# A change to a kernel

A Trainium2 kernel in Tile for eight cores. Each change is traced through the code before it is run; then its result is given, and at the end why.

## The inputs

From the reference program:

~~~python
kernel_name = 'mk_adj_resnorm_d1_adj_r2_cd0312'
_drawn_inputs = setup_float32
def setup_float32(seed: int=0):
    np.random.seed(seed)
    _w = jnp.asarray
    def _rec_inputs():
        import jax
        import jax.numpy as jnp
        _gk = jax.random.key(0)
        x = -0.000929 + 1 * jax.random.normal(jax.random.fold_in(_gk, 1), (2048, 256), jnp.float32)
        _a = jax.random.bernoulli(jax.random.fold_in(_gk, 2), 0.00390625, (2048, 2048))
        _af = _a.astype(jnp.float32)
        _af = _af * jax.random.uniform(jax.random.fold_in(_gk, 3), (2048, 2048), jnp.float32, 0.05, 5.22011)
        adj = _af
        return (x, adj)
    x, adj = _rec_inputs()
    def _L0_gnn_setup():
        import jax, jax.numpy as jnp
        import numpy as np
        N = 1024
        HID = 256
        H = 8
        key = jax.random.key(0)
        ks = jax.random.split(key, 8)
        x = jax.random.normal(ks[0], (N, HID), dtype=jnp.float32)
        sp = jax.random.normal(ks[1], (N, N), dtype=jnp.float32)
        zero_mask = jax.random.uniform(ks[2], (N, N)) < 0.2
        spatial_encoding = jnp.where(zero_mask, 0.0, sp)
        edge_encoding = jax.random.normal(ks[3], (N, N), dtype=jnp.float32)
        s = 1.0 / np.sqrt(HID)
        Wq = jax.random.normal(ks[4], (HID, HID * H), dtype=jnp.float32) * s
        Wk = jax.random.normal(ks[5], (HID, HID * H), dtype=jnp.float32) * s
        Wv = jax.random.normal(ks[6], (HID, HID * H), dtype=jnp.float32) * s
        Wout = jax.random.normal(ks[7], (HID * H, HID), dtype=jnp.float32) * (1.0 / np.sqrt(HID * H))
        return {'x': x, 'spatial_encoding': spatial_encoding, 'edge_encoding': edge_encoding, 'Wq': Wq, 'Wk': Wk, 'Wv': Wv, 'Wout': Wout}
    _L0_gnn_all = _L0_gnn_setup()
    _L0_gnn_in = {k: v for k, v in _L0_gnn_all.items() if k in ('Wq', 'Wk', 'Wv', 'Wout')}
    del _L0_gnn_all
    return {'x': x, 'adj': adj, 'L0_gnn_Wq': _L0_gnn_in['Wq'], 'L0_gnn_Wk': _L0_gnn_in['Wk'], 'L0_gnn_Wv': _L0_gnn_in['Wv'], 'L0_gnn_Wout': _L0_gnn_in['Wout']}
def setup_float32(seed=0):
    import zlib
    import numpy as np
    out = dict(_drawn_inputs(seed))
    spreads = {}
    factors = {}
    for name, (base, spread) in spreads.items():
        noise = np.random.default_rng([zlib.crc32(name.encode()), seed]).standard_normal(out[name].shape)
        drawn = base * np.exp(spread * noise) if base else spread * noise
        out[name] = jnp.asarray(drawn.astype(out[name].dtype))
    for name, factor in factors.items():
        out[name] = (out[name] * factor).astype(out[name].dtype)
    return out
def setup_inputs():
    return {k: jnp.asarray(v).astype(jnp.bfloat16) for k, v in setup_float32(0).items()}
~~~

## The kernel

This version passes the check below.

~~~python
from contextlib import ExitStack
from concourse import mybir
from concourse.masks import make_identity
CORES = ("core_a", "core_b", "hbm")
BF = mybir.dt.bfloat16
F32 = mybir.dt.float32
ALU = mybir.AluOpType
ACTF = mybir.ActivationFunctionType
AX = mybir.AxisListType
PE = mybir.EngineType.PE
DVE = mybir.EngineType.DVE
ACT = mybir.EngineType.Activation
def input_shard_spec():
    return {
        "x": (CORES, None),
        "adj": (CORES, None),
        "L0_gnn_Wout": (CORES, None),
    }
def kernel(tc, ins, outs):
    nc = tc.nc
    x, adj = ins["x"], ins["adj"]
    wq, wk, wv, wout = (ins["L0_gnn_W" + n] for n in ("q", "k", "v", "out"))
    out = outs[0]
    BLOCKS = [(0, 0, 4), (1, 0, 4), (2, 0, 4), (3, 0, 3), (3, 3, 1)]
    NB = 4
    with ExitStack() as st:
        const = st.enter_context(tc.sbuf_pool(name="const", bufs=1))
        work = st.enter_context(tc.sbuf_pool(name="work", bufs=2))
        loop = st.enter_context(tc.sbuf_pool(name="loop", bufs=4))
        ps = st.enter_context(tc.psum_pool(name="ps", bufs=4))
        pacc = st.enter_context(tc.psum_pool(name="pacc", bufs=1))
        st.enter_context(tc.manual_schedule(engines={PE, ACT, DVE}))
        nc.scalar.preload_act_table_set("natural_log_exp_and_others")
        ident = const.tile([128, 128], BF, name="ident")
        make_identity(nc, ident[:])
        xs = const.tile([128, 2, 256], BF, name="xs")
        nc.sync.dma_start(out=xs[:], in_=x.rearrange("(h p) k -> p h k", p=128))
        W = {n: const.tile([128, 2, 2048], BF, name="w" + n) for n in "kqv"}
        wdram = {"k": wk, "q": wq, "v": wv}
        def load_w(n, half):
            cols = slice(half * 1024, half * 1024 + 1024)
            nc.sync.dma_start(out=W[n][:, :, cols], in_=wdram[n].rearrange("(h p) c -> p h c", p=128)[:, :, cols])
        adjt = [const.tile([128, 2048], BF, name=f"adj{t}") for t in range(2)]
        load_w("k", 0)
        nc.sync.dma_start(out=adjt[0][:], in_=adj[0:128, :])
        load_w("k", 1)
        load_w("q", 0)
        load_w("q", 1)
        nc.sync.dma_start(out=adjt[1][:], in_=adj[128:256, :])
        load_w("v", 0)
        load_w("v", 1)
        wo = const.tile([128, 2, 256], BF, name="wo")
        nc.sync.dma_start(out=wo[:], in_=wout.rearrange("(h p) k -> p h k", p=128))
        xl = const.tile([64, NB, 256], BF, name="xl")
        nc.sync.dma_start(out=xl[:], in_=x.rearrange("(b w) k -> w b k", w=64))
        x16 = const.tile([16, 256], BF, name="x16")
        nc.sync.dma_start(out=x16[:], in_=x[240:256, :])
        zw = const.tile([128, 512], BF, name="zw")
        nc.vector.memset(zw[:], 0.0)
        eps = const.tile([128, 1], F32, name="eps")
        nc.vector.memset(eps[:], 1e-5)
        warm = ps.tile([128, 512], F32, name="warm", tag="s")
        for _ in range(8):
            nc.tensor.matmul(warm[:], zw[:, 0:128], zw[:], start=True, stop=True)
        sel = const.tile([128, 4, 64], BF, name="sel")
        nc.gpsimd.memset(sel[:], 0.0)
        s16 = const.tile([128, 16], BF, name="s16")
        with nc.allow_low_precision(reason="exact 0/1"):
            nc.vector.tensor_reduce(
                out=s16[:], in_=ident[:].rearrange("k (R p) -> k p R", p=16), axis=AX.X, op=ALU.add
            )
        for s in range(4):
            nc.gpsimd.tensor_copy(sel[:, s, 16 * s : 16 * s + 16], s16[:])
        xT = const.tile([128, 2, 256], BF, name="xT")
        pt = ps.tile([128, 2, 256], BF, name="pt", tag="s")
        for kc in range(2):
            for h in range(2):
                nc.tensor.transpose(pt[:, kc, h * 128 : h * 128 + 128], xs[:, h, kc * 128 : kc * 128 + 128], ident[:])
        nc.scalar.copy(xT[:], pt[:])
        wsend = const.tile([128, NB, 16, 64], BF, name="wsend")
        every = const.tile([128, NB, 8, 16, 64], BF, name="every")
        psend = W["k"][:].rearrange("p a (b d) -> p (a b) d", d=256)
        precv = const.tile([128, 16, 256], BF, name="precv")
        frecv = const.tile([128, 8, 256], BF, name="frecv")
        ysend = W["q"][0:64, 0, 0:1024].rearrange("p (b d) -> p b d", b=NB)
        yall = const.tile([64, NB, 8, 256], BF, name="yall")
        xres = const.tile([128, 256], BF, name="xres")
        QT = const.tile([128, 2, 16, 8, 16], BF, name="QT")
        KT = const.tile([128, 2, 8, 256], BF, name="KT")
        VT = const.tile([128, 2, 8, 256], BF, name="VT")
        V = const.tile([128, 16, 257], BF, name="V")
        nc.gpsimd.memset(V[:, :, 256:257], 1.0)
        wn, tts, nms = {}, {}, {}
        def gate_dve(t):
            tt = tts[t] = work.tile([128, 2048], BF, name="tt")
            nc.vector.tensor_scalar(tt[:], adjt[t][:], 0.0, -1.0e30, ALU.is_equal, ALU.mult)
            yield
            nc.vector.tensor_tensor(tt[:], tt[:], adjt[t][:], ALU.add)
            yield
            m1 = work.tile([128, 1024], BF, name="m1")
            nc.vector.tensor_tensor(m1[:], tt[:, 0:1024], tt[:, 1024:2048], ALU.max)
            nc.vector.tensor_tensor(m1[:, 0:512], m1[:, 0:512], m1[:, 512:1024], ALU.max)
            yield
            nc.vector.tensor_tensor(m1[:, 0:256], m1[:, 0:256], m1[:, 256:512], ALU.max)
            mx = work.tile([128, 1], F32, name="mx")
            nc.vector.tensor_reduce(out=mx[:], in_=m1[:, 0:256], axis=AX.X, op=ALU.max)
            nm = nms[t] = work.tile([128, 1], F32, name="nm")
            nc.vector.tensor_scalar(nm[:], mx[:], -5.0e5, -2.0, ALU.max, ALU.mult)
            yield
        def gate_exp(t):
            wn[t] = work.tile([128, 8, 256], BF, name="wn")
            nc.scalar.activation(
                out=wn[t][:], in_=tts[t][:].rearrange("n (r j) -> n j r", j=8), func=ACTF.Exp, bias=nms[t][:],
                scale=2.0,
            )
        def gate_transpose(t, g):
            pt = ps.tile([128, 8, 128], BF, name="ptw", tag="s")
            for c in range(8):
                mc = 8 * g + c
                nc.tensor.transpose(pt[:, c, :], wn[t][:, mc // 2, (mc % 2) * 128 : (mc % 2) * 128 + 128], ident[:])
            dst = wsend[:, 2 * t : 2 * t + 2, 8 * g : 8 * g + 8, :].rearrange("p b c w -> p c b w")
            src = pt[:].rearrange("p c (b w) -> p c b w", b=2)
            if g == 0:
                nc.vector.tensor_copy(dst, src)
            else:
                nc.scalar.copy(dst, src)
        def project(n, j, on_act):
            pp = ps.tile([128, 2, 256], F32, name="pp", tag="s")
            for dc in range(2):
                for kc in range(2):
                    nc.tensor.matmul(
                        pp[:, dc, :], W[n][:, kc, j * 256 + dc * 128 : j * 256 + dc * 128 + 128], xT[:, kc, :],
                        start=(kc == 0), stop=(kc == 1),
                    )
            if n == "q":
                dst = QT[:].rearrange("d c B R (l j) -> d c R B l j", j=8)[:, :, :, :, :, j]
                src = pp[:].rearrange("d c (R B l) -> d c R B l", R=8, B=16)
                nc.scalar.copy(dst[:, 0], src[:, 0])
                nc.vector.tensor_copy(dst[:, 1], src[:, 1])
            else:
                dst = (KT if n == "k" else VT)[:, :, j, :]
                if on_act:
                    nc.scalar.copy(dst, pp[:])
                else:
                    nc.vector.tensor_copy(dst, pp[:])
        def project_v2(mp):
            pp = ps.tile([128, 2, 256], F32, name="pv", tag="s")
            for h in range(2):
                for dc in range(2):
                    nc.tensor.matmul(
                        pp[:, h, :], VT[:, dc, mp, h * 128 : h * 128 + 128], wo[:, dc, :],
                        start=(dc == 0), stop=(dc == 1),
                    )
            if mp % 2:
                nc.scalar.copy(V[:, 2 * mp : 2 * mp + 2, 0:256], pp[:])
            else:
                nc.vector.tensor_copy(V[:, 2 * mp : 2 * mp + 2, 0:256], pp[:])
        with tc.collective(
            replica_groups=[list(range(8))], shared_outs=[every[:], precv[:], yall[:], frecv[:], xres[:]], sems=14
        ) as cc:
            sems = list(cc.sems)
            def send(out_ap, in_ap, acquire, **kw):
                sem = sems.pop(0)
                inc = cc.remote_dma_broadcast_einops(out_ap, in_ap, remote_sem=sem, **kw)
                cc.wait_inc(sem, inc, acquire=[acquire])
            def gather_w(b):
                send(
                    every[:, b].rearrange("p R c n -> p R (c n)"), wsend[:, b].rearrange("p c n -> p (c n)"),
                    every[:, b], repeat="R p e -> S p R e",
                )
            def layernorm(y, rows, dst):
                stt = work.tile([128, 6], F32, name="stt")
                nc.vector.bn_stats(stt[0:rows], y)
                mv = work.tile([128, 2], F32, name="mv")
                nc.vector.bn_aggr(mv[0:rows], stt[0:rows])
                yield
                ri = work.tile([128, 1], F32, name="ri")
                nc.scalar.activation(out=ri[0:rows], in_=mv[0:rows, 1:2], func=ACTF.Ln, bias=eps[0:rows], scale=1.0)
                nc.scalar.activation(out=ri[0:rows], in_=ri[0:rows], func=ACTF.Exp, scale=-0.5)
                yield
                nc.vector.tensor_scalar(dst, y, mv[0:rows, 0:1], ri[0:rows], ALU.subtract, ALU.mult)
            for j in range(8):
                project("k", j, True)
            for _ in gate_dve(0):
                pass
            gate_exp(0)
            for j in range(4):
                project("q", j, True)
            gate_transpose(0, 0)
            gate_transpose(0, 1)
            gather_w(0)
            gather_w(1)
            for j in range(4, 8):
                project("q", j, True)
            g1 = gate_dve(1)
            for j in range(8):
                project("v", j, j % 2 == 1)
                if j % 2 == 1:
                    next(g1)
            for mp in range(8):
                project_v2(mp)
                if mp == 2:
                    gate_exp(1)
            items = []
            for bi, (b, s0, ns) in enumerate(BLOCKS):
                per = 512 // (128 * ns) if ns in (1, 2, 4) else 1
                for m0 in range(0, 16, per):
                    items.append((bi, list(range(m0, m0 + per))))
            es, ptiles, accs = {}, {}, {}
            def scores(k):
                bi, mcs = items[k]
                b, s0, ns = BLOCKS[bi]
                n = 128 * ns
                sp = ps.tile([128, len(mcs), n], F32, name="sp", tag="s")
                for i, mc in enumerate(mcs):
                    for dc in range(2):
                        nc.tensor.matmul(
                            sp[:, i, :], KT[:, dc, mc // 2, (mc % 2) * 128 : (mc % 2) * 128 + 128],
                            QT[:, dc, 4 * b + s0 : 4 * b + s0 + ns].rearrange("d B R q -> d (B R q)"),
                            start=(dc == 0), stop=(dc == 1),
                        )
                e = es[k] = loop.tile([128, len(mcs), n], BF, name="e")
                nc.scalar.activation(out=e[:], in_=sp[:], func=ACTF.Exp, scale=1.0 / 16.0)
            def gate(k):
                bi, mcs = items[k]
                b, s0, ns = BLOCKS[bi]
                e = es.pop(k)
                p = ptiles[k] = loop.tile([128, len(mcs), ns, 8, 16], BF, name="p")
                if ns > 1:
                    for i, mc in enumerate(mcs):
                        nc.vector.tensor_tensor(
                            p[:, i], e[:, i].rearrange("m (s R q) -> m s R q", s=ns, R=8),
                            every[:, b, :, mc, 16 * s0 : 16 * (s0 + ns)].rearrange("m R (s q) -> m s R q", s=ns),
                            ALU.mult,
                        )
                else:
                    nc.vector.tensor_tensor(
                        p[:, :, 0], e[:].rearrange("m c (R q) -> m c R q", R=8),
                        every[:, b, :, mcs[0] : mcs[-1] + 1, 16 * s0 : 16 * s0 + 16].rearrange("m R c q -> m c R q"),
                        ALU.mult,
                    )
            def attend(k):
                bi, mcs = items[k]
                b, s0, ns = BLOCKS[bi]
                p = ptiles.pop(k)
                if mcs[0] == 0:
                    for s in range(ns):
                        accs[bi, s] = pacc.tile([128, 257], F32, name=f"acc{s0 + s}")
                for i, mc in enumerate(mcs):
                    for s in range(ns):
                        nc.tensor.matmul(
                            accs[bi, s][:], p[:, i, s].rearrange("m R q -> m (R q)"), V[:, mc, :],
                            start=(mc == 0), stop=(mc == 15),
                        )
            def finish(bi):
                b, s0, ns = BLOCKS[bi]
                B0 = 4 * b + s0
                rr = work.tile([128, 4], F32, name="rr")
                for s in range(ns):
                    nc.vector.tensor_scalar(rr[:, s : s + 1], accs[bi, s][:, 256:257], 1e-30, None, ALU.max)
                    nc.vector.reciprocal(rr[:, s : s + 1], rr[:, s : s + 1])
                    if s % 2 == 1:
                        for s_ in (s, s - 1):
                            dst, src = psend[:, B0 + s_, :], accs[bi, s_][:, 0:256]
                            if s_ % 2:
                                nc.scalar.activation(out=dst, in_=src, func=ACTF.Copy, scale=rr[:, s_ : s_ + 1])
                            else:
                                nc.vector.tensor_scalar(dst, src, rr[:, s_ : s_ + 1], None, ALU.mult)
                if ns % 2:
                    s = ns - 1
                    nc.vector.tensor_scalar(
                        psend[:, B0 + s, :], accs[bi, s][:, 0:256], rr[:, s : s + 1], None, ALU.mult
                    )
                if bi < len(BLOCKS) - 1:
                    send(
                        precv[:, B0 : B0 + ns].rearrange("p s d -> p (s d)"),
                        psend[:, B0 : B0 + ns].rearrange("p s d -> p (s d)"),
                        precv[:, B0 : B0 + ns], rearrange="R (S p) e -> S (R p) e",
                    )
                else:
                    send(frecv[:], psend[:, B0, :], frecv[:], repeat="R p f -> S p R f")
            def reduce_own(bi):
                b, s0, ns = BLOCKS[bi]
                rows = 16 * ns
                rs = ps.tile([64, 256], F32, name="rs", tag="s")
                for s in range(ns):
                    nc.tensor.matmul(
                        rs[:], sel[:, s, :], precv[:, 4 * b + s0 + s, :], start=(s == 0), stop=(s == ns - 1)
                    )
                yield
                y = work.tile([64, 256], F32, name="y")
                nc.vector.tensor_tensor(y[0:rows], rs[0:rows], xl[0:rows, b, :], ALU.add)
                yield from layernorm(y[0:rows], rows, ysend[0:rows, b, :])
                send(
                    yall[0:rows, b], ysend[0:rows, b, :], yall[0:rows, b], repeat="R p f -> S p R f",
                )
                nc.sync.dma_start(
                    out=out.rearrange("(R b w) d -> b w R d", R=8, b=NB)[b, 0:rows], in_=yall[0:rows, b]
                )
                yield
            LA = 3
            last_of, first_of = {}, {}
            for k, (bi, _) in enumerate(items):
                first_of.setdefault(bi, k)
                last_of[bi] = k
            for k in range(LA):
                scores(k)
                gate(k)
            side = None
            for k in range(len(items)):
                bi = items[k][0]
                if k + LA < len(items):
                    scores(k + LA)
                if k == last_of[bi]:
                    attend(k)
                    finish(bi)
                    if k + LA < len(items):
                        gate(k + LA)
                else:
                    if k + LA < len(items):
                        gate(k + LA)
                    attend(k)
                if k in (3, 4):
                    gate_transpose(1, k - 3)
                    if k == 4:
                        gather_w(2)
                        gather_w(3)
                        send(xres[:], x16[:], xres[:], repeat="R q d -> S (R q) d")
                if 1 <= bi < 4 and k - first_of[bi] == 6:
                    side = reduce_own(bi - 1)
                if side is not None:
                    next(side, None)
            for _ in reduce_own(3):
                pass
            fs = ps.tile([128, 256], F32, name="fs", tag="s")
            for r in range(8):
                nc.tensor.matmul(fs[:], ident[:], frecv[:, r, :], start=(r == 0), stop=(r == 7))
            y = work.tile([128, 256], F32, name="yf")
            nc.vector.tensor_tensor(y[:], fs[:], xres[:], ALU.add)
            yo = const.tile([128, 256], BF, name="yo")
            for _ in layernorm(y[:], 128, yo[:]):
                pass
            for R in range(8):
                eng = nc.sync if R % 2 else nc.scalar
                eng.dma_start(out=out[256 * R + 240 : 256 * R + 256, :], in_=yo[16 * R : 16 * R + 16, :])
~~~

## The check

Each version is built for the chip and then run in the instruction-level simulator with its race detector on. The run must end, and the outputs must be finite and agree with the reference within bounds. A version can fail by a data race, a semaphore race, a deadlock, NaN or inf, wrong values, a read of memory that it has not written, or a refusal by the build. The simulator fills memory that was never written with NaN and refuses most reads of bytes that still belong to an earlier tile. Tile gives a tile its slot at its first write; tiles of one tag take their slots in the order in which the code first writes them, while other ready work may be reordered; a deadlock over slots is found when the kernel is built.

## Change 1, to the kernel above

~~~diff
--- before.py
+++ after.py
@@ -26,22 +26,24 @@
     with ExitStack() as st:
         const = st.enter_context(tc.sbuf_pool(name="const", bufs=1))
         work = st.enter_context(tc.sbuf_pool(name="work", bufs=2))
-        loop = st.enter_context(tc.sbuf_pool(name="loop", bufs=4))
         ps = st.enter_context(tc.psum_pool(name="ps", bufs=4))
         pacc = st.enter_context(tc.psum_pool(name="pacc", bufs=1))
+        early_stack = ExitStack()
+        early = early_stack.enter_context(tc.sbuf_pool(name="early", bufs=1))
         st.enter_context(tc.manual_schedule(engines={PE, ACT, DVE}))
         nc.scalar.preload_act_table_set("natural_log_exp_and_others")
         ident = const.tile([128, 128], BF, name="ident")
         make_identity(nc, ident[:])
-        xs = const.tile([128, 2, 256], BF, name="xs")
+        xs = early.tile([128, 2, 256], BF, name="xs")
         nc.sync.dma_start(out=xs[:], in_=x.rearrange("(h p) k -> p h k", p=128))
-        W = {n: const.tile([128, 2, 2048], BF, name="w" + n) for n in "kqv"}
+        W = {n: early.tile([128, 2, 2048], BF, name="w" + n) for n in "kqv"}
         wdram = {"k": wk, "q": wq, "v": wv}
-        def load_w(n, half):
-            cols = slice(half * 1024, half * 1024 + 1024)
+        def load_w(n, half, lo=0, hi=1024):
+            cols = slice(half * 1024 + lo, half * 1024 + hi)
             nc.sync.dma_start(out=W[n][:, :, cols], in_=wdram[n].rearrange("(h p) c -> p h c", p=128)[:, :, cols])
-        adjt = [const.tile([128, 2048], BF, name=f"adj{t}") for t in range(2)]
-        load_w("k", 0)
+        adjt = [early.tile([128, 2048], BF, name=f"adj{t}") for t in range(2)]
+        load_w("k", 0, 0, 512)
+        load_w("k", 0, 512, 1024)
         nc.sync.dma_start(out=adjt[0][:], in_=adj[0:128, :])
         load_w("k", 1)
         load_w("q", 0)
@@ -49,18 +51,18 @@
         nc.sync.dma_start(out=adjt[1][:], in_=adj[128:256, :])
         load_w("v", 0)
         load_w("v", 1)
-        wo = const.tile([128, 2, 256], BF, name="wo")
+        wo = early.tile([128, 2, 256], BF, name="wo")
         nc.sync.dma_start(out=wo[:], in_=wout.rearrange("(h p) k -> p h k", p=128))
         xl = const.tile([64, NB, 256], BF, name="xl")
         nc.sync.dma_start(out=xl[:], in_=x.rearrange("(b w) k -> w b k", w=64))
         x16 = const.tile([16, 256], BF, name="x16")
         nc.sync.dma_start(out=x16[:], in_=x[240:256, :])
-        zw = const.tile([128, 512], BF, name="zw")
+        zw = early.tile([128, 512], BF, name="zw")
         nc.vector.memset(zw[:], 0.0)
         eps = const.tile([128, 1], F32, name="eps")
         nc.vector.memset(eps[:], 1e-5)
         warm = ps.tile([128, 512], F32, name="warm", tag="s")
-        for _ in range(8):
+        for _ in range(7):
             nc.tensor.matmul(warm[:], zw[:, 0:128], zw[:], start=True, stop=True)
         sel = const.tile([128, 4, 64], BF, name="sel")
         nc.gpsimd.memset(sel[:], 0.0)
@@ -76,29 +78,29 @@
         for kc in range(2):
             for h in range(2):
                 nc.tensor.transpose(pt[:, kc, h * 128 : h * 128 + 128], xs[:, h, kc * 128 : kc * 128 + 128], ident[:])
-        nc.scalar.copy(xT[:], pt[:])
+        nc.scalar.copy(xT[:, 0], pt[:, 0])
+        nc.vector.tensor_copy(xT[:, 1], pt[:, 1])
         wsend = const.tile([128, NB, 16, 64], BF, name="wsend")
         every = const.tile([128, NB, 8, 16, 64], BF, name="every")
-        psend = W["k"][:].rearrange("p a (b d) -> p (a b) d", d=256)
-        precv = const.tile([128, 16, 256], BF, name="precv")
+        precv = const.tile([64, 3, 8, 256], BF, name="precv")
+        precv3 = const.tile([128, 3, 256], BF, name="precv3")
         frecv = const.tile([128, 8, 256], BF, name="frecv")
-        ysend = W["q"][0:64, 0, 0:1024].rearrange("p (b d) -> p b d", b=NB)
         yall = const.tile([64, NB, 8, 256], BF, name="yall")
         xres = const.tile([128, 256], BF, name="xres")
         QT = const.tile([128, 2, 16, 8, 16], BF, name="QT")
         KT = const.tile([128, 2, 8, 256], BF, name="KT")
-        VT = const.tile([128, 2, 8, 256], BF, name="VT")
+        VT = early.tile([128, 2, 8, 256], BF, name="VT")
         V = const.tile([128, 16, 257], BF, name="V")
         nc.gpsimd.memset(V[:, :, 256:257], 1.0)
-        wn, tts, nms = {}, {}, {}
+        wn, nms = {}, {}
         def gate_dve(t):
-            tt = tts[t] = work.tile([128, 2048], BF, name="tt")
+            tt = early.tile([128, 2048], BF, name="tt")
             nc.vector.tensor_scalar(tt[:], adjt[t][:], 0.0, -1.0e30, ALU.is_equal, ALU.mult)
             yield
-            nc.vector.tensor_tensor(tt[:], tt[:], adjt[t][:], ALU.add)
+            nc.vector.tensor_tensor(adjt[t][:], tt[:], adjt[t][:], ALU.add)
             yield
-            m1 = work.tile([128, 1024], BF, name="m1")
-            nc.vector.tensor_tensor(m1[:], tt[:, 0:1024], tt[:, 1024:2048], ALU.max)
+            m1 = tt
+            nc.vector.tensor_tensor(m1[:, 0:1024], adjt[t][:, 0:1024], adjt[t][:, 1024:2048], ALU.max)
             nc.vector.tensor_tensor(m1[:, 0:512], m1[:, 0:512], m1[:, 512:1024], ALU.max)
             yield
             nc.vector.tensor_tensor(m1[:, 0:256], m1[:, 0:256], m1[:, 256:512], ALU.max)
@@ -110,7 +112,7 @@
         def gate_exp(t):
             wn[t] = work.tile([128, 8, 256], BF, name="wn")
             nc.scalar.activation(
-                out=wn[t][:], in_=tts[t][:].rearrange("n (r j) -> n j r", j=8), func=ACTF.Exp, bias=nms[t][:],
+                out=wn[t][:], in_=adjt[t][:].rearrange("n (r j) -> n j r", j=8), func=ACTF.Exp, bias=nms[t][:],
                 scale=2.0,
             )
         def gate_transpose(t, g):
@@ -124,8 +126,14 @@
                 nc.vector.tensor_copy(dst, src)
             else:
                 nc.scalar.copy(dst, src)
+        banks = {"n": 0}
+        def bank(shape):
+            banks["n"] += 1
+            if banks["n"] % 2:
+                return ps.tile(shape, F32, name="pp", tag="s")
+            return pacc.tile(shape, F32, name="pa", tag=f"acc{banks['n'] // 2 % 4}")
         def project(n, j, on_act):
-            pp = ps.tile([128, 2, 256], F32, name="pp", tag="s")
+            pp = bank([128, 2, 256])
             for dc in range(2):
                 for kc in range(2):
                     nc.tensor.matmul(
@@ -144,7 +152,7 @@
                 else:
                     nc.vector.tensor_copy(dst, pp[:])
         def project_v2(mp):
-            pp = ps.tile([128, 2, 256], F32, name="pv", tag="s")
+            pp = bank([128, 2, 256])
             for h in range(2):
                 for dc in range(2):
                     nc.tensor.matmul(
@@ -156,7 +164,7 @@
             else:
                 nc.vector.tensor_copy(V[:, 2 * mp : 2 * mp + 2, 0:256], pp[:])
         with tc.collective(
-            replica_groups=[list(range(8))], shared_outs=[every[:], precv[:], yall[:], frecv[:], xres[:]], sems=14
+            replica_groups=[list(range(8))], shared_outs=[every[:], precv[:], precv3[:], yall[:], frecv[:], xres[:]], sems=14
         ) as cc:
             sems = list(cc.sems)
             def send(out_ap, in_ap, acquire, **kw):
@@ -201,6 +209,11 @@
                 project_v2(mp)
                 if mp == 2:
                     gate_exp(1)
+            early_stack.close()
+            loop = st.enter_context(tc.sbuf_pool(name="loop", bufs=6, reuse_waits="tile"))
+            late = st.enter_context(tc.sbuf_pool(name="late", bufs=1, reuse_waits="tile"))
+            psend = late.tile([128, 16, 256], BF, name="psend")
+            ysend = late.tile([64, NB, 256], BF, name="ysend")
             items = []
             for bi, (b, s0, ns) in enumerate(BLOCKS):
                 per = 512 // (128 * ns) if ns in (1, 2, 4) else 1
@@ -258,39 +271,27 @@
                 rr = work.tile([128, 4], F32, name="rr")
                 for s in range(ns):
                     nc.vector.tensor_scalar(rr[:, s : s + 1], accs[bi, s][:, 256:257], 1e-30, None, ALU.max)
-                    nc.vector.reciprocal(rr[:, s : s + 1], rr[:, s : s + 1])
-                    if s % 2 == 1:
-                        for s_ in (s, s - 1):
-                            dst, src = psend[:, B0 + s_, :], accs[bi, s_][:, 0:256]
-                            if s_ % 2:
-                                nc.scalar.activation(out=dst, in_=src, func=ACTF.Copy, scale=rr[:, s_ : s_ + 1])
-                            else:
-                                nc.vector.tensor_scalar(dst, src, rr[:, s_ : s_ + 1], None, ALU.mult)
-                if ns % 2:
-                    s = ns - 1
-                    nc.vector.tensor_scalar(
-                        psend[:, B0 + s, :], accs[bi, s][:, 0:256], rr[:, s : s + 1], None, ALU.mult
-                    )
-                if bi < len(BLOCKS) - 1:
+                nc.vector.reciprocal(rr[:, 0:ns], rr[:, 0:ns])
+                for s in range(ns):
+                    dst, src = psend[:, B0 + s, :], accs[bi, s][:, 0:256]
+                    if s % 2:
+                        nc.scalar.activation(out=dst, in_=src, func=ACTF.Copy, scale=rr[:, s : s + 1])
+                    else:
+                        nc.vector.tensor_scalar(dst, src, rr[:, s : s + 1], None, ALU.mult)
+                if bi < 3:
                     send(
-                        precv[:, B0 : B0 + ns].rearrange("p s d -> p (s d)"),
+                        precv[:, bi], psend[:, B0 : B0 + ns], precv[:, bi], rearrange="R (S p) s d -> S (s p) R d",
+                    )
+                elif bi == 3:
+                    send(
+                        precv3[:].rearrange("p s d -> p (s d)"),
                         psend[:, B0 : B0 + ns].rearrange("p s d -> p (s d)"),
-                        precv[:, B0 : B0 + ns], rearrange="R (S p) e -> S (R p) e",
+                        precv3[:], rearrange="R (S p) e -> S (R p) e",
                     )
                 else:
                     send(frecv[:], psend[:, B0, :], frecv[:], repeat="R p f -> S p R f")
-            def reduce_own(bi):
-                b, s0, ns = BLOCKS[bi]
-                rows = 16 * ns
-                rs = ps.tile([64, 256], F32, name="rs", tag="s")
-                for s in range(ns):
-                    nc.tensor.matmul(
-                        rs[:], sel[:, s, :], precv[:, 4 * b + s0 + s, :], start=(s == 0), stop=(s == ns - 1)
-                    )
-                yield
-                y = work.tile([64, 256], F32, name="y")
-                nc.vector.tensor_tensor(y[0:rows], rs[0:rows], xl[0:rows, b, :], ALU.add)
-                yield from layernorm(y[0:rows], rows, ysend[0:rows, b, :])
+            def store_own(b, rows, y):
+                yield from layernorm(y, rows, ysend[0:rows, b, :])
                 send(
                     yall[0:rows, b], ysend[0:rows, b, :], yall[0:rows, b], repeat="R p f -> S p R f",
                 )
@@ -298,48 +299,64 @@
                     out=out.rearrange("(R b w) d -> b w R d", R=8, b=NB)[b, 0:rows], in_=yall[0:rows, b]
                 )
                 yield
-            LA = 3
+            def reduce_dve(b):
+                y = work.tile([64, 256], F32, name="y")
+                for c in range(4):
+                    cs = slice(64 * c, 64 * c + 64)
+                    nc.vector.tensor_reduce(
+                        out=y[:, cs], in_=precv[:, b, :, cs].rearrange("w R d -> w d R"), axis=AX.X, op=ALU.add
+                    )
+                    yield
+                nc.vector.tensor_tensor(y[:], y[:], xl[:, b, :], ALU.add)
+                yield from store_own(b, 64, y[:])
+            def reduce_pe():
+                rs = ps.tile([64, 256], F32, name="rs", tag="s")
+                nc.tensor.matmul(rs[0:48], ident[0:64, 0:48], xl[:, 3, :], start=True, stop=False)
+                for s in range(3):
+                    nc.tensor.matmul(rs[0:48], sel[:, s, 0:48], precv3[:, s, :], start=False, stop=(s == 2))
+                yield from store_own(3, 48, rs[0:48])
             last_of, first_of = {}, {}
             for k, (bi, _) in enumerate(items):
                 first_of.setdefault(bi, k)
                 last_of[bi] = k
-            for k in range(LA):
-                scores(k)
-                gate(k)
+            ahead = {"s": 0, "g": 0}
+            def scores_to(k):
+                while ahead["s"] < min(k, len(items) - 1) + 1:
+                    scores(ahead["s"])
+                    ahead["s"] += 1
+            def gates_to(k):
+                while ahead["g"] < min(k, len(items) - 1) + 1:
+                    gate(ahead["g"])
+                    ahead["g"] += 1
             side = None
             for k in range(len(items)):
                 bi = items[k][0]
-                if k + LA < len(items):
-                    scores(k + LA)
+                boundary = 0 < bi < 4 and k == first_of[bi]
+                scores_to(k + (4 if boundary else 3))
+                if k != last_of[bi] or bi == 3:
+                    gates_to(k + 3)
+                attend(k)
                 if k == last_of[bi]:
-                    attend(k)
                     finish(bi)
-                    if k + LA < len(items):
-                        gate(k + LA)
-                else:
-                    if k + LA < len(items):
-                        gate(k + LA)
-                    attend(k)
                 if k in (3, 4):
                     gate_transpose(1, k - 3)
                     if k == 4:
                         gather_w(2)
                         gather_w(3)
                         send(xres[:], x16[:], xres[:], repeat="R q d -> S (R q) d")
-                if 1 <= bi < 4 and k - first_of[bi] == 6:
-                    side = reduce_own(bi - 1)
+                if 1 <= bi < 4 and k - first_of[bi] == 5:
+                    side = reduce_dve(bi - 1)
                 if side is not None:
                     next(side, None)
-            for _ in reduce_own(3):
+            for _ in reduce_pe():
                 pass
             fs = ps.tile([128, 256], F32, name="fs", tag="s")
+            nc.tensor.matmul(fs[:], ident[:], xres[:], start=True, stop=False)
             for r in range(8):
-                nc.tensor.matmul(fs[:], ident[:], frecv[:, r, :], start=(r == 0), stop=(r == 7))
-            y = work.tile([128, 256], F32, name="yf")
-            nc.vector.tensor_tensor(y[:], fs[:], xres[:], ALU.add)
-            yo = const.tile([128, 256], BF, name="yo")
-            for _ in layernorm(y[:], 128, yo[:]):
+                nc.tensor.matmul(fs[:], ident[:], frecv[:, r, :], start=False, stop=(r == 7))
+            yo = late.tile([128, 256], BF, name="yo")
+            for _ in layernorm(fs[:], 128, yo[:]):
                 pass
-            for R in range(8):
-                eng = nc.sync if R % 2 else nc.scalar
-                eng.dma_start(out=out[256 * R + 240 : 256 * R + 256, :], in_=yo[16 * R : 16 * R + 16, :])
+            nc.sync.dma_start(
+                out=out.rearrange("(R B q) d -> B R q d", R=8, B=16)[15], in_=yo[:]
+            )
~~~

### Trace

1. The diff in order.
 - Pools: `loop` moves later; `early` (bufs=1) takes `xs`, `W`, `adjt`, `wo`, `zw`, `VT`, `tt`.
 - `load_w` gets column bounds, and the first `k` half becomes two loads; warm-up is 7 matmuls.
 - The `xT` copy is split between ACT and DVE.
 - `psend`/`ysend` leave `W`; `precv` becomes [64,3,8,256], and `precv3` is new.
 - `gate_dve` writes back into `adjt` and uses `tt` as `m1`.
 - `bank()` alternates ps tag `s` with pacc tags `acc0..3`.
 - `early_stack.close()`, then pools `loop` (bufs=6) and `late`.
 - `finish` is reordered and has a new send form; reductions become `reduce_dve` and `reduce_pe`; the lookahead is recast.
 - `fs` takes `xres` through PE; layernorm reads PSUM; the last store is one DMA.

2. Are all bytes of W["k"] columns 0:1024 loaded? The calls cover 0:512 and 512:1024, and `load_w("k", 1)` covers 1024:2048. Closed.

3. Does the split `xT` copy collide in PSUM? `pt` holds 2*256*2 = 1024 bytes, one bank, read by ACT and DVE. The Trainium skill says that even two reads of one bank and quadrant collide. Both readers use the same tile, whose same-bank accesses by two engines Tile orders. Projections read both halves of `xT` under its own name, so they wait for both copies.

4. In-place gate: `tensor_tensor(adjt[t], tt, adjt[t], ADD)` has identical output and input addresses. Then `m1 = tt` is overwritten from `adjt`, and all of this is on DVE with dependencies tracked. The exp reads the masked sum from `adjt[t]`, the bytes formerly in `tt`. The second `tt` shares the single slot; its first write follows the last reader of the first, the max reduction of gate 0. No cycle.

5. `bank()`: call 1 takes ps, 2 takes acc1, 4 acc2, 6 acc3, 8 acc0; call 32 (the last V projection) takes acc0. A [128,2,256] fp32 tile is 2048 bytes, exactly one bank; ps 4 plus pacc 4 makes 8 banks. Does the second group's start spoil the first? `dc=0` (or `h=0`) has both its products before the next start; only bits are cleared, not data. The later `acc{s0+s}` tiles first get written by `attend(0)`, after every projection copy was issued. No circular wait.

6. Does anything use `early` after the close? `W`, `VT`, `wo`, `xs`, `zw` have their last reads in the projections; `gate_exp(1)` at mp=2 reads `adjt[1]`, and `g1` received four `next` calls at j=1,3,5,7, all before the close. `gate_transpose(1, ...)` reads `wn`, in `work`. The new owners `e`, `p`, `psend`, `ysend`, `yo` take tracked slots that wait on the old tiles' accessors. Remote writes land only in `every`, `precv`, `precv3`, `yall`, `frecv`, `xres`, all in `const`, so no peer can hit recycled bytes.

7. Space: const is about 137.5 KB, with `every` 65536 and `precv` 12288; work about 10.5 KB; early 48128. That is near 196 KB, below roughly 208 KiB by more than 5 KiB. The late pools total about 23 KB and fit in the freed room.

8. Lookahead, 68 items. k=0: scores 0..3, gates 0..3, attend 0. Middle, k=15 (last of block 0): scores reach 18, gates stay at 17, attend 15, finish. k=16 boundary: scores to 20, gates to 19, attend 16. Ungated `e` peak: 18,19,20, three of 6; live `p`: 16..19, four of 6. PE's extra score tile takes a ps slot whose earlier exp is already in ACT order. `attend(16)` needs acc0..3 released by `finish(0)`, which depends only on attend 15. Last: k=63 is the end of block 3, gates reach 66; block 4 uses acc3, last freed by block 2, so only the order of block 2's finish matters. k=67 clamps at 67. No deadlock follows.

9. `finish`: each `rr[:, s]` is written for s<ns before `reciprocal(rr[:, 0:ns])`; ACT and DVE read different accumulator banks. Every psend column block is written before its send.

10. New send: psend [128,4,256] as `R (S p) s d`, out [64,8,256] as `(s p) R d`: 8*16 = 128 partitions in, 4*16 = 64 out, sizes agree. Does the move of `s` into partitions mis-address? The Trainium skill warns that an SBUF DMA pattern with a later dim stepping partitions is misplaced. Whether the helper emits one pattern or one per `s` is not printed, so no fault can be derived here. Sends: 4+1+5+4 = 14, equal to `sems=14`; `acquire` names the region later read.

11. `reduce_dve`: chunks of 64 columns cover 256; output fp32, so no low-precision refusal. Sum over R at partition 16s+p gives row w, matching `xl[:, b, :]`. Starting at offset 5, it makes seven yields through offset 11, so the next side job at offset 5 of the next block never drops unfinished work. For b=2 it ends inside block 3's 16 items.

12. `reduce_pe`: `ident[0:64, 0:48]` with `xl[:, 3, :]`, K=64, M=48, returns rows 0..47. `sel[:, s, 0:48]` puts slice s at 16s; s=2 ends at 48. One start opens the group, three matmuls add in the same columns; TensorE writes are in issue order. Its first tile starts at row 0, as do the full ones, so no distinct row tile offset appears. `precv3` is the (R p) form from bi==3. bn_stats and `tensor_scalar` each take a single PSUM tensor input, legal on VectorE.

13. `fs`: ident times `xres` starts, eight frecv adds follow; the rows are (R q) on both. The final DMA pairs out [8,16,256] with yo [128,256]: 32768 elements each, in the same R,q,d order, source partition in dim 0. Whether the builder wants equal ranks is not shown; counts and order agree, so values are right if accepted.

14. Riskiest new accesses: the `(s p)` send and the last DMA's differing rank; each has matching counts and consistent indices. The recycling of `early` is closed by all its reads being issued before `early_stack.close()` and by tile-level waits. No fault is certain; the forecast is a pass, with residual doubt on those two builder forms.

Verdict before the run: it passes the check (chance of passing: 72 in 100).

### Result

The version passed the check.

## Why change 1 passed

A near version read memory that it had not written, or went out of bounds:

~~~text
concourse.bass_interp.WorkerFailure: Worker process crashed during simulation: 1 (exit code 1), 2 (exit code 1), 3 (exit code 1), 4 (exit code 1), 5 (exit code 1), 6 (exit code 1), 7 (exit code 1)
Worker 1 raised ValueError: yo_1366: access pattern [[4096, 8], [1, 4096]] at element offset 0, with 2-byte elements, spans bytes [0, 8192) of each partition, counted from the tensor's first byte there, but the tensor's bytes there are [0, 512). On trn2 a run past the end does not wrap into the next partition: it lands on whatever is allocated after the tensor in the same one. Keep the access inside the tensor, or allocate one tensor that covers the whole range
[cut]
~~~

From that version to this one:

~~~diff
--- before.py
+++ after.py
@@ -359,4 +359,4 @@
                 pass
             nc.sync.dma_start(
-                out=out.rearrange("(R B q) d -> B R q d", R=8, B=16)[15], in_=yo[:].rearrange("(R q) d -> R q d", R=8)
+                out=out.rearrange("(R B q) d -> B R q d", R=8, B=16)[15], in_=yo[:]
             )
~~~

The easiest place to break is the merged last store, which replaces eight stores from `yo[16 * R : 16 * R + 16, :]`. Its DRAM side has three dimensions, [8, 16, 256]. Its SBUF side is `in_=yo[:]`: 128 partitions in dim 0, with 256 two-byte elements (512 bytes) in each.

Both sides hold 32768 elements in the order R, q, d, so partition 16R+q goes to output row 256R+240+q.

The near version viewed the same tile as `yo[:].rearrange("(R q) d -> R q d", R=8)`. That leaves 8 entries in dim 0, each 4096 elements (16 × 256) apart, and folds q and d into a run of 4096. The message prints exactly this: `[[4096, 8], [1, 4096]]` spans bytes [0, 8192) of a partition, where the tensor has [0, 512).

The deciding rule is in the message and in the Trainium skill's DMA page: the partition comes from dim 0 alone, and a later run stays in its partition and passes the tensor's end. Plain `yo[:]` keeps all 128 partitions in dim 0 and each run at 256 elements, so nothing leaves the tile. The skill says that such a pattern on trn2 reads whatever is allocated after the tensor; the near version was not run on a chip.

The trace in hindsight. The forecast was right. Step 13 decided it: 32768 elements on each side, the same R, q, d order, and "source partition in dim 0". It did not say that splitting the partitions to match the ranks would be the fault. The result settles its doubt: the builder accepts differing ranks.

Step 6 is false where "`xs`, `zw` have their last reads in the projections": `xs` is last read by the transposes into `pt`, and `zw` by the seven warm-up matmuls. Both come before the close, so its finding stands.

Step 8 puts the peak of ungated `e` tiles at three; at k=0 `scores_to(3)` issues four (0 to 3) before the first gate, which still fits the 6 slots. Step 9 is false where "ACT and DVE read different accumulator banks": the DVE `ALU.max` reads column 256 of every accumulator, the odd ones that ACT scales included. ACT's reads need `rr`, which the DVE `reciprocal` writes after those reads, so that finding stands too.

Step 10 rested on the helper's unprinted lowering of `S (s p) R d`; the pass accepts that form in the simulator. Step 6's waits rested on `reuse_waits="tile"`, whose meaning is not printed.

To carry over. When several SBUF stores are merged into one DMA, write out the SBUF side's [step, count] list: all partitions must stay in dim 0, and no later run may exceed the tile's own bytes per partition. Reshape the DRAM side instead.
